# A change to a kernel

A Trainium2 kernel in raw Bass. Each change is traced through the code before it is run; then its result is given, and at the end why.

## The inputs

From the reference program:

~~~python
kernel_name = 'mk_decoder_postln_d4_seqx_r4_11e1e7'
~~~

The reference program's inputs, by name, type and shape:

~~~text
x: float32 [2, 1024, 256]
ctx_1024: float32 [2, 77, 256]
mask_S2_ik0: int32 [77]
mask_BxS2_bf0: bool [2, 77]
mask_Bx1xSxS2_ik1: int32 [2, 1, 1024, 77]
L0_attn_w_i: float32 [256]
L0_attn_w_f: float32 [256]
L0_attn_w_h: float32 [256]
L0_xattn_qkv_w: float32 [768, 256]
L0_xattn_proj_w: float32 [256, 256]
L0_xattn_proj_b: float32 [256]
L0_ffn_W_exp: float32 [256, 1024]
L0_ffn_b_exp: float32 [1024]
L0_ffn_up_weights: float32 [10, 512, 2, 2]
L0_ffn_up_bias: float32 [1024]
L0_ffn_down_weights: float32 [10, 512, 2, 2]
L0_ffn_W_con: float32 [1024, 256]
L0_ffn_b_con: float32 [256]
L0_ffn_down_bias: float32 [256]
L1_attn_Wq: float32 [256, 256]
L1_attn_bq: float32 [256]
L1_attn_Wk: float32 [256, 256]
L1_attn_bk: float32 [256]
L1_attn_Wv: float32 [256, 256]
L1_attn_bv: float32 [256]
L1_attn_Wo: float32 [256, 256]
L1_attn_bo: float32 [256]
L1_xattn_Wq: float32 [256, 256]
L1_xattn_Wk: float32 [256, 256]
L1_xattn_Wv: float32 [256, 256]
L1_xattn_Wo: float32 [256, 256]
L1_ffn_Wr: float32 [256, 8]
L1_ffn_Wg: float32 [8, 256, 512]
L1_ffn_Wu: float32 [8, 256, 512]
L1_ffn_Wd: float32 [8, 512, 256]
L1_ffn_Sg: float32 [256, 512]
L1_ffn_Su: float32 [256, 512]
L1_ffn_Sd: float32 [512, 256]
L2_attn_Wq: float32 [16, 16]
L2_attn_Wk: float32 [16, 16]
L2_attn_Wv: float32 [16, 16]
L2_attn_W_out: float32 [256, 256]
L2_attn_b_out: float32 [256]
L2_xattn_Wq: float32 [256, 64]
L2_xattn_bq: float32 [64]
L2_xattn_Wk: float32 [256, 64]
L2_xattn_bk: float32 [64]
L2_ffn_gate_W: float32 [256, 8]
L2_ffn_W1: float32 [8, 256, 128]
L2_ffn_b1: float32 [8, 128]
L2_ffn_W2: float32 [8, 128, 256]
L2_ffn_b2: float32 [8, 256]
L2_ffn_Ws1: float32 [256, 128]
L2_ffn_bs1: float32 [128]
L2_ffn_Ws2: float32 [128, 256]
L2_ffn_bs2: float32 [256]
L2_ffn_route_scale: float32 []
L3_attn_Wq: float32 [256, 256]
L3_attn_Wk: float32 [256, 256]
L3_attn_Wv: float32 [256, 256]
L3_attn_Wo: float32 [256, 256]
L3_xattn_Wq: float32 [256, 256]
L3_xattn_Wk: float32 [256, 256]
L3_xattn_Wv: float32 [256, 256]
L3_xattn_Wo: float32 [256, 256]
L3_ffn_router_w: float32 [256, 16]
L3_ffn_router_b: float32 [16]
L3_ffn_w1: float32 [16, 256, 512]
L3_ffn_b1: float32 [16, 512]
L3_ffn_w2: float32 [16, 512, 256]
L3_ffn_b2: float32 [16, 256]
~~~

## The kernel

This version passes the check below. Parts that the changes do not touch are left out, as marked.

~~~python
from contextlib import ExitStack
import concourse.bass as bass
from concourse import mybir
F32 = mybir.dt.float32
F32R = mybir.dt.float32r
BF16 = mybir.dt.bfloat16
I32 = mybir.dt.int32
U8 = mybir.dt.uint8
U32 = mybir.dt.uint32
ALU = mybir.AluOpType
ACT = mybir.ActivationFunctionType
AX = mybir.AxisListType
P = 128
D = 256
KT = D // P
NB = 2
S = 1024
T = NB * S
NT = T // P
CH = 512
NCH = T // CH
M = 77
# ... lines 23 to 41 left out
def sems(nc, names):
    return named(**{n: nc.alloc_semaphore(f"{n}_{tag()}") for n in names.split()})
def sbuf(nc, st, name, shape, dt=F32):
    return st.enter_context(nc.sbuf_tensor(f"{name}_{tag()}", shape, dt))
def sbuf_right(nc, st, name, shape, dt=F32):
    return st.enter_context(nc.sbuf_tensor(f"{name}_{tag()}", shape, dt, side="right"))
def psum(nc, st, name, shape, dt=F32):
    return st.enter_context(nc.psum_tensor(f"{name}_{tag()}", shape, dt))
def over(ap, n):
    return ap.unsqueeze(1).broadcast_to([ap.shape[0], n, ap.shape[1]])
def last(ap, n):
    return ap.unsqueeze(2).broadcast_to([ap.shape[0], ap.shape[1], n])
def constants(nc, env, st, dram):
    s = sems(nc, "ident_cleared cleared ident_shaped minus_shaped shaped x0 x1 x2 x3 pad_loaded")
# ... lines 56 to 59 left out
    def load_x(sp, i):
        k, b = i // NB, i % NB
        sp.dma_start(env.xT[:, k, b * S:(b + 1) * S], dram.xT[k * P:(k + 1) * P, b * S:(b + 1) * S]).then_inc(x_in[i], 16)
# ... lines 63 to 112 left out
def attention_front(nc, env, st, dram, w_count, folded=False):
# ... lines 114 to 119 left out
    s = sems(nc, "bias_ready bv_loaded cleared folds folded filled hi_kept lowered keys_opened0 keys_opened1 queries_opened0 queries_opened1")
# ... lines 121 to 125 left out
    def load(sp):
# ... lines 127 to 129 left out
        if bv is not None:
# ... lines 131 to 142 left out
    def project(pe, bank, i, stored, freed):
# ... lines 144 to 148 left out
        pe.wait_ge(stored, (i // 2 + 1) * CH // P)
        if freed:
            pe.wait_ge(s.lowered, freed)
        if folded:
            if i == 0:
                pe.wait_ge(s.folded, 1)
            pe.matmul(bank, env.fold[:, :], env.xT[:, 0, cols], start=True, stop=True, skip_group_check=True).then_inc(s.filled, 1)
            return
        for kt in range(KT):
            mm = pe.matmul(bank, env.w3[:, 1 - which, kt, 0:P], env.xT[:, kt, cols], start=(kt == 0), stop=(kt == KT - 1),
                           skip_group_check=True)
        mm.then_inc(s.filled, 1)
    def keep(act, bank, i, stored):
# ... lines 162 to 164 left out
        if folded and which:
            act.wait_ge(stored, (i // 2 + 1) * CH // P)
            act.activation(parts[:, 1, 0, cols], env.xT[:, 0, cols], ACT.Copy).then_inc(s.hi_kept, 1)
            return
        act.wait_ge(s.filled, i // 2 + 1 if folded else i + 1)
        act.activation(parts[:, which, 0, cols], bank, ACT.Identity, bias=bias[:, 1 - which, 0:1]).then_inc(s.hi_kept, 1)
    def lower(dve, bank, i):
        which, cols = at(i)
        dve.wait_ge(s.hi_kept, i + 1)
        if folded and which:
            dve.tensor_tensor(parts[:, 1, 1, cols], env.xT[:, 0, cols], parts[:, 1, 0, cols].bitcast(F32), ALU.subtract).then_inc(s.lowered, 1)
            return
        dve.scalar_tensor_tensor(out=parts[:, which, 1, cols], in0=bank, scalar=bias[:, 1 - which, 0:1],
                                 in1=parts[:, which, 0, cols].bitcast(F32), op0=ALU.add, op1=ALU.subtract).then_inc(s.lowered, 1)
# ... lines 179 to 199 left out
def plain_front(nc, env, st, w_count):
    dense = sbuf_right(nc, st, "dense", [P, 2, S])
    first = sbuf_right(nc, st, "first", [P, 2, S])
    s = sems(nc, "cleared filled kept ones_set keys_opened0 keys_opened1 queries_opened0 queries_opened1")
# ... lines 204 to 211 left out
    def project(pe, bank, i, stored, freed):
# ... lines 213 to 215 left out
        pe.wait_ge(stored, (i // 2 + 1) * CH // P)
        if freed:
            pe.wait_ge(s.kept, freed)
        for kt in range(KT):
            mm = pe.matmul(bank, env.w3[:, 1 - which, kt, 0:P], env.xT[:, kt, cols], start=(kt == 0), stop=(kt == KT - 1),
                           skip_group_check=True)
        mm.then_inc(s.filled, 1)
    def keep(act, bank, i, stored):
        which, cols = at(i)
        act.wait_ge(s.filled, i + 1)
# ... lines 226 to 246 left out
                 keep=staticmethod(keep), lower=None, copy=staticmethod(copy), copy_keys=staticmethod(copy_keys),
                 copy_queries=staticmethod(copy_queries), await_copies=staticmethod(await_copies))
def row_norm(nc, env, products, rows=None, kept=True, ahead=None, masks=None, route=None, front=None):
    extra = 1 if route or front else 0
    RING = 4 if kept else 6 - extra
# ... lines 252 to 259 stand in the diff
        tr_ps = psum(nc, st, "tr_ps", [P, TRING, CH])
        z = sbuf(nc, st, "z", [P, ZRING, D]) if kept else None
        stat = sbuf(nc, st, "stat", [P, 2, 6])
        mv = sbuf(nc, st, "mv", [P, NT, 2])
        std = sbuf(nc, st, "std", [P, NT])
        rstd = sbuf(nc, st, "rstd", [P, NT])
        shift = sbuf(nc, st, "shift", [P, NT])
# ... lines 267 to 270 left out
        if ahead or route:
            @block.sync
            def _(sp):
                if route:
                    sp.dma_start(env.wr[:, :, 0:route.E], route.Wr).then_inc(s.router_loaded, 16)
                    if route.b is not None:
                        sp.dma_start(env.rb[:, 0:route.E], route.b.partition_broadcast(P)).then_inc(s.bias_loaded, 16)
# ... lines 278 to 283 left out
                if route and route.b is not None:
                    sp.wait_ge(s.bias_loaded, 16)
# ... lines 286 to 293 left out
        def tokens(t):
            return rows(t) if rows else slice(t * P, (t + 1) * P)
# ... lines 296 to 298 left out
        def _(pe):
            def turn(t):
                pe.wait_ge(s.normed, t + 1)
                if t >= TRING:
                    pe.wait_ge(s.stored, t - TRING + 1)
                for k in range(KT):
                    mm = pe.transpose(tr_ps[:, t % TRING, k * P:(k + 1) * P], env.x[:, t, k * P:(k + 1) * P], env.ident[:, :])
                mm.then_inc(s.spun, 1)
            def score(t):
                if t == 0:
                    pe.wait_ge(s.router_loaded, 16)
                pe.wait_ge(s.stored, t + 1)
# ... lines 311 to 317 stand in the diff
                    i = (10, 12, 14, 17).index(n)
                    front.project(pe, front_ps[:, :], i, s.stored, i)
            for t in range(NT):
                if t >= RING:
                    pe.wait_ge(s.summed if kept else s.normed, t - RING + 1)
                mm = products(pe, t, y_ps[:, t % RING, 0:D], kept)
                if not kept:
                    for k in range(KT):
                        mm = pe.matmul(y_ps[:, t % RING, k * P:(k + 1) * P], env.xT[:, k, tokens(t)], env.ident[:, :],
                                       start=False, stop=True, skip_group_check=True)
                mm.then_inc(s.y_ready, 1)
                if t >= LAG:
                    turn(t - LAG)
                first_projection(t)
                if route and t >= LAG + 3:
                    score(t - LAG - 3)
            for t in range(NT - LAG, NT):
                turn(t)
                first_projection(t + LAG)
                if route:
                    score(t - 3)
            for t in range(NT - 3 if route else NT, NT):
                score(t)
        @block.vector
        def _(dve):
            def add(t):
                dve.wait_ge(s.y_ready, t + 1)
                if kept:
                    if t >= ZRING:
                        dve.wait_ge(s.normed, t - ZRING + 1)
                    dve.tensor_tensor(z[:, t % ZRING, :], y_ps[:, t % RING, 0:D], env.x[:, t, :], ALU.add).then_inc(s.summed, 1)
            def measure(t):
                dve.wait_ge(s.stated, t + 1)
                dve.bn_aggr(mv[:, t, :], stat[:, t % 2, :]).then_inc(s.measured, 1)
            def invert(q):
                dve.wait_ge(s.rooted, q + 1)
                dve.reciprocal(rstd[:, 2 * q:2 * q + 2], std[:, 2 * q:2 * q + 2]).then_inc(s.inverted, 1)
            def offset(q):
# ... lines 356 to 361 stand in the diff
                if closing:
                    invert(t // 2 - 1)
                if t:
                    measure(t - 1)
                if kept:
                    dve.wait_ge(s.summed, t + 1)
                if t >= 2:
                    dve.wait_ge(s.measured, t - 1)
                dve.bn_stats(stat[:, t % 2, :], summed_rows(t)).then_inc(s.stated, 1)
                if closing:
# ... lines 372 to 383 stand in the diff
        def _(act):
            def store(t):
                act.wait_ge(s.spun, t + 1)
                act.activation(env.xT[:, :, tokens(t)], tr_ps[:, t % TRING, 0:D].rearrange("p (k n) -> p k n", k=KT), ACT.Copy)\
                   .then_inc(s.stored, 1)
            def root(q):
                act.wait_ge(s.measured, 2 * q + 2)
                act.activation(std[:, 2 * q:2 * q + 2], mv[:, 2 * q:2 * q + 2, 1], ACT.Sqrt, bias=env.eps[:, 0:1]).then_inc(s.rooted, 1)
            def normalise(t):
                act.activation(env.x[:, t, :], summed_rows(t), ACT.Identity, bias=shift[:, t:t + 1], scale=rstd[:, t:t + 1])\
                   .then_inc(s.normed, 1)
# ... lines 395 to 397 left out
            for q in range(NT // 2):
                act.wait_ge(s.shifted, q + 1)
# ... lines 400 to 403 left out
                if front and q in (3, 4, 5, 7):
                    front.keep(act, front_ps[:, :], (3, 4, 5, 7).index(q), s.stored)
# ... lines 406 to 417 left out
def folding(nc, env, st, dram, fold, begin):
# ... lines 419 to 432 left out
    A = psum(nc, st, "A", [P, NB8, D])
    B = psum(nc, st, "B", [P, NB8, D])
    s = sems(nc, "coef_u0 coef_u1 coef_u2 coef_d0 coef_d1 coef_d2 coef_d3 coef_d4 coef_d5 u_step d_step up_loaded down_loaded up_bias_loaded marked up_spread down_spread "
# ... lines 436 to 493 left out
    def marks(dve):
# ... lines 495 to 497 left out
        dve.tensor_reduce(seeds[:, 0, :], by_low.rearrange("p a j -> p j a"), AX.X, ALU.add).then_inc(s.marked, 1)
        dve.tensor_reduce(spots[:, 0, :], by_low, AX.X, ALU.add).then_inc(s.marked, 1)
        dve.tensor_reduce(seeds[:, 1, :], by_high, AX.X, ALU.add).then_inc(s.marked, 1)
        dve.tensor_reduce(spots[:, 1, :], by_high.rearrange("p c i -> p i c"), AX.X, ALU.add).then_inc(s.marked, 1)
        dve.wait_ge(s.marked, 4)
    def chain(eng, n):
        high, down = n in (1, 2), n // 2
        y, tmp = small[:, down], part[:, down]
        step, done = (s.d_step, s.down_spread) if down else (s.u_step, s.up_spread)
        eng.tensor_copy(y, over(seeds[:, int(high), :], NB8)).then_inc(step, 1)
        for t in range(STEPS):
# ... lines 509 to 519 left out
            for x in range(2):
                eng.tensor_tensor(pairs(tmp, x), pairs(y, 1 - x), pairs(par, x), ALU.mult).then_inc(step, 1)
            eng.wait_ge(step, steps_done(i) - 2)
            eng.tensor_tensor(y, y, own, ALU.mult).then_inc(step, 1)
# ... lines 524 to 535 left out
        eng.tensor_tensor(to, a, b, ALU.mult).then_inc(done, 1)
        eng.wait_ge(done, n % 2 + 1)
# ... lines 538 to 611 left out
def min_gru(nc, env, dram, weights, fold, ahead, first):
    with ExitStack() as st:
# ... lines 614 to 616 left out
        s = sems(nc, "loaded negated abs_done exp_done ln_done relu_done soft_done diff_done gates_done half_done sig_done "
                         "top_done v_done scanned")
        with ExitStack() as inner:
# ... lines 620 to 642 left out
            def _(act):
# ... lines 644 to 654 left out
                def exponents(n):
                    act.wait_ge(s.abs_done, 2 * (n + 1))
                    act.activation(mag[:, n % 2], mag[:, n % 2], ACT.Exp, scale=-1.0).then_inc(s.exp_done, 1)
# ... lines 658 to 660 left out
                def gates(n):
# ... lines 662 to 665 left out
                    act.activation(low[:, z, :], env.xT[:, k, b * S:(b + 1) * S], ACT.Sigmoid, scale=w["h"][:, k:k + 1]).then_inc(s.sig_done, 1)
# ... lines 667 to 697 left out
            def _(dve):
                beside.marks(dve)
                dve.wait_ge(s.loaded, 48)
                for g in "fi":
                    dve.tensor_scalar(neg[g][:, :], w[g][:, :], -1.0, None, ALU.mult).then_inc(s.negated, 1)
                def soften(n):
# ... lines 704 to 708 left out
                    dve.tensor_tensor(diff[:, n, :], relu[:, z, 0, :], relu[:, z, 1, :], ALU.subtract).then_inc(s.diff_done, 1)
# ... lines 710 to 714 left out
                def scan(n):
# ... lines 716 to 722 left out
                    dve.tensor_tensor(hid[:, z, :], hid[:, z, :], gate[:, z, 1, :], ALU.mult).then_inc(s.v_done, 1)
                    dve.wait_ge(s.v_done, n + 1)
                    dve.wait_ge(s.gates_done, 2 * n + 2)
                    dve.tensor_tensor_scan(h_out[:, k, b * S:(b + 1) * S], gate[:, z, 0, :], hid[:, z, :], 0.0,
                                           ALU.mult, ALU.add).then_inc(s.scanned, 1)
# ... lines 728 to 742 left out
def wide_cross(nc, env, dram, loaded):
# ... lines 744 to 746 left out
    QT = HT // 2
    UNITS = NT // QT
    wkT, wq, wvT = env.w3[:, 0], env.w3[:, 1], env.w3[:, 2]
    with ExitStack() as st:
# ... lines 751 to 757 left out
        sc = sbuf(nc, st, "sc", [P, 2, QT, M])
        rowmax = sbuf(nc, st, "rowmax", [P, UNITS, QT])
# ... lines 760 to 903 left out
        row_norm(nc, env, proj, rows=rows, kept=False)
# ... lines 905 to 1014 left out
def stacked_attention(nc, env, dram, kind, scale, w_count, front, ahead=None):
    TL = S // P
    HALVES = S // CH
# ... lines 1018 to 1021 left out
    LAG = 2
# ... lines 1023 to 1032 left out
    biased = "bv" in dram
# ... lines 1034 to 1085 left out
    with ExitStack() as st:
# ... lines 1087 to 1089 left out
        with ExitStack() as inner:
# ... lines 1091 to 1120 left out
            def filled(key):
# ... lines 1122 to 1519 left out
        row_norm(nc, env, project, ahead=ahead)
def self_attention(nc, env, dram, kind, scale, w_count, front, ahead=None, masks=None):
    TL = S // P
    HALVES = S // CH
# ... lines 1524 to 1527 left out
    LAG = 2
# ... lines 1529 to 1535 left out
    biased = "bv" in dram
# ... lines 1537 to 1586 left out
    with ExitStack() as st:
# ... lines 1588 to 1590 left out
        with ExitStack() as inner:
# ... lines 1592 to 1621 left out
            def filled(key):
# ... lines 1623 to 1962 left out
        row_norm(nc, env, project, ahead=ahead, masks=masks)
def cross_attention(nc, env, dram, kind, hd, scale, weights, w_count, mask=None, ahead=None, route=None, split=None, early=None):
    G = HD // hd
# ... lines 1966 to 1970 left out
    HALVES = S // CH
# ... lines 1972 to 1987 left out
    with ExitStack() as st:
        wo = sbuf(nc, st, "wo", [P, KT, D]) if G == 1 else None
        o = sbuf(nc, st, "o", [P, KT, T])
        with ExitStack() as inner:
# ... lines 1992 to 2162 left out
            def _(act):
# ... lines 2164 to 2184 left out
                for g in range(N):
                    b = units[g][0]
                    for h in range(HALVES):
# ... lines 2188 to 2190 left out
                        for p in range(2):
                            act.wait_ge(s.s_ready, 2 * hc + p + 1)
                            to, ins = prob[:, hc % 2, 2 * p:2 * p + 2, :], st_ps[0:M, 2 * p:2 * p + 2, :]
# ... lines 2194 to 2202 left out
            def _(dve):
# ... lines 2204 to 2214 left out
                def evacuate(g, h, gg):
# ... lines 2216 to 2227 left out
                    done = g * HALVES + h if G == 2 else g // 2 * HALVES + h
# ... lines 2229 to 2289 left out
def dense_moe(nc, env, dram, E, topk, split, ahead, opening):
# ... lines 2291 to 2296 left out
    with ExitStack() as st:
        y = sbuf(nc, st, "y", [P, KT, T])
        y_bias = sbuf(nc, st, "y_bias", [P, KT])
        with ExitStack() as inner:
# ... lines 2301 to 2305 left out
            sc = sbuf(nc, inner, "sc", [P, NT, E])
            e_id = sbuf(nc, inner, "e_id", [P, E])
            top = sbuf(nc, inner, "top", [P, NT, 8])
            topi = sbuf(nc, inner, "topi", [P, NT, 8], U32)
            idf = sbuf(nc, inner, "idf", [P, NT, topk])
            eq = sbuf(nc, inner, "eq", [P, NT, topk, E])
            g = sbuf(nc, inner, "g", [P, NT, topk])
            total = sbuf(nc, inner, "total", [P, NT])
# ... lines 2314 to 2321 left out
            g_ready = (s.g_ready0, s.g_ready1)
            hid_ps = psum(nc, inner, "hid_ps", [P, R, CH])
            y_ps = psum(nc, inner, "y_ps", [P, HV, KT, CH])
            logits = env.logits[:, 0:NT * E].rearrange("p (t e) -> p t e", e=E)
# ... lines 2326 to 2422 left out
            def _(dve):
                done = [0]
                def link(ins):
                    done[0] += 1
                    ins.then_inc(s.chain, 1)
                    dve.wait_ge(s.chain, done[0])
# ... lines 2429 to 2439 left out
                for t in range(NT):
                    ins = dve.max(top[:, t, :], sc[:, t, :])
# ... lines 2442 to 2444 left out
                for t in range(NT):
                    ins = dve.max_index(topi[:, t, :], top[:, t, :], sc[:, t, :])
# ... lines 2447 to 2462 left out
                for m in range(TURNS):
# ... lines 2464 to 2467 left out
                    for f in range(NF):
# ... lines 2469 to 2472 left out
                        else:
                            dve.wait_ge(g_ready[q % 2], 16 * (q // 2 + 1))
                        up = lift[:, n % R, :]
                        dve.tensor_tensor(up, up, gate[:, q % 2, f, half * CH:(half + 1) * CH], ALU.mult).then_inc(s.gated, 1)
# ... lines 2477 to 2479 left out
                        dve.tensor_tensor(hid_lo[:, half, f, :], up, hid_hi[:, half, f, :].bitcast(F32), ALU.subtract).then_inc(s.mul_done, 1)
# ... lines 2481 to 2488 left out
def routed_moe(nc, env, dram, E, K, F, glu, shared, out=None, ahead=None, front=None, early=None):
# ... lines 2490 to 2496 left out
    biased = not glu
# ... lines 2498 to 2513 left out
    with ExitStack() as st:
        z = sbuf(nc, st, "z", [P, NT, D])
        b2 = sbuf(nc, st, "b2", [E, D])
        sc = env.wide[:, 4 * KT * P:4 * KT * P + NT * E].rearrange("p (t e) -> p t e", t=NT) if biased else sbuf(nc, st, "sc", [P, NT, E])
        rowmax = sbuf(nc, st, "rowmax", [P, NT])
        top = sbuf(nc, st, "top", [P, NT, 8])
        topi = sbuf(nc, st, "topi", [P, NT, 8], U32)
        total = sbuf(nc, st, "total", [P, NT])
        g = sbuf(nc, st, "g", [P, NT, K])
        idf = sbuf(nc, st, "idf", [P, NT, K])
# ... lines 2524 to 2583 left out
        s = sems(nc, "loaded filled rows_stored chain acted sel_ready ranked marked placed weighted listed sources_ready "
# ... lines 2585 to 2590 left out
        stored = (s.stored0, s.stored1, s.stored2, s.stored3)
# ... lines 2592 to 2612 left out
        def _(sp):
# ... lines 2614 to 2628 left out
            for r in range(4):
                sp.wait_ge(stored[r], 16 * len(range(r, NBLK, 4)))
# ... lines 2631 to 2641 left out
            if out is not None:
                for n, u in enumerate(finishing):
                    these = slice(u * PAIR, (u + 1) * PAIR)
                    sp.wait_ge(s.normed, PAIR * (n + 1))
# ... lines 2646 to 2648 left out
        def _(pool):
            def iota(out, pattern, base, step):
                pool.iota(out, pattern, base=base, channel_multiplier=step, allow_small_or_imprecise_dtypes=True).then_inc(s.filled, 1)
# ... lines 2652 to 2658 left out
            pool.memset(fresh[:, :, :], 1.0).then_inc(s.filled, 1)
            pool.wait_ge(s.filled, 8)
            pool.memset(fresh[:, :, 0:1], 0.0).then_inc(s.filled, 1)
# ... lines 2662 to 2670 left out
            for j in range(NBLK):
# ... lines 2672 to 2676 left out
                pool.indirect_dma_start(out=yk, out_offset=bass.IndirectOffsetOnAxis(ap=dst[:, j:j + 1], axis=0),
                                        in_=yb[:, j % 4, :], in_offset=None).then_inc(stored[j % 4], 16)
# ... lines 2679 to 2682 left out
        def _(pe):
# ... lines 2684 to 2689 left out
            def shared_up(c):
                for f in range(NF):
# ... lines 2692 to 2694 left out
                    for a in range(NW):
                        for k in range(KT):
                            mm = pe.matmul(A[:, n % 2 * 2 + a, :], up_w(sw, a, k, f), env.xT[:, k, c * CH:(c + 1) * CH],
# ... lines 2698 to 2714 left out
            pe.matmul(C[:, 1, 0:TE], env.after[:, :], flat, start=True, stop=True).then_inc(s.ranked, 1)
# ... lines 2716 to 2765 left out
            def drop(j):
                if biased:
# ... lines 2768 to 2784 left out
            for j in range(NBLK):
# ... lines 2786 to 2788 left out
                if biased and j < 2:
                    turn_gates(j)
                if j:
                    drop(j - 1)
                    if biased and 0 <= j - 2 < NT:
# ... lines 2794 to 2808 left out
            for t in range(NT if out is None else 0):
                pe.wait_ge(s.normed, t + 1)
                if t >= 2:
                    pe.wait_ge(s.kept, t - 1)
                for k in range(KT):
                    mm = pe.transpose(B[:, t % 2, k * P:(k + 1) * P], env.x[:, t, k * P:(k + 1) * P], env.ident[:, :])
                mm.then_inc(s.spun, 1)
                if front and t in (5, 6, 9, 10):
                    i = (5, 6, 9, 10).index(t)
                    front.project(pe, A[:, i, :], i, s.kept, 0)
# ... lines 2819 to 2825 stand in the diff
                    act_e.wait_ge(s.s_up, n + 1)
                    if c >= 2 and f == 0:
                        act_e.wait_ge(s.z_ready, (c - 1) * (CH // P))
                    act_e.activation(act[:, c % 2, f, :], A[:, n % 2 * 2, :], ACT.Silu).then_inc(s.s_act, 1)
            def turn(j):
                act_e.wait_ge(s.t_ready, j + 1)
                if j >= 2:
                    act_e.wait_ge(s.up_ready, j - 1)
                act_e.activation(xbT[:, j % 2].rearrange("p k n -> p (k n)"), B[:, j % 2, 0:D], ACT.Copy).then_inc(s.t_kept, 1)
            def keep(u):
                for t in range(u * PAIR, (u + 1) * PAIR):
                    act_e.wait_ge(s.spun, t + 1)
                    act_e.activation(env.xT[:, :, t * P:(t + 1) * P], B[:, t % 2, 0:D].rearrange("p (k n) -> p k n", k=KT), ACT.Copy)\
                         .then_inc(s.kept, 1)
            def raise_down(j):
                act_e.wait_ge(w_ready[j % WB], 16 * (j // WB + 1))
                if j >= 2:
                    act_e.wait_ge(s.down_done, j - 1)
                act_e.activation(down_hi[:, j % 2, :], down_rows(j), ACT.Copy).then_inc(s.down_high, 1)
            if biased:
                raise_down(0)
            turn(0)
            for j in range(NBLK):
                if j + 1 < NBLK:
                    turn(j + 1)
                act_e.wait_ge(s.up_ready, j + 1)
                if glu:
                    if j >= 2:
                        act_e.wait_ge(s.hid_ready, j - 1)
                    else:
                        act_e.wait_ge(s.s_hid, NCH * NF)
                    act_e.activation(act[:, j % 2, :, 0:TB], A[:, j % 2 * 2, :].rearrange("p (f n) -> p f n", f=NF), ACT.Silu).then_inc(s.act_ready, 1)
                else:
                    if j >= 2:
                        act_e.wait_ge(s.hid_low, j - 1)
                    for f in range(NF):
                        a = act_e.activation(hid[:, j % 2, f, 0:TB], A[:, j % 2 * 2, f * TB:(f + 1) * TB], ACT.Gelu,
# ... lines 2863 to 2866 left out
                    if j < 2:
                        act_e.wait_ge(s.gT_ready, j + 1)
                        for a in range(2):
                            at = j * (T // 2) + a * CH
                            kept = act_e.activation(gT[:, at:at + CH], A[0:E, 1 + 2 * a, :], ACT.Copy)
                        kept.then_inc(s.gT_kept, 1)
                    part = j - (NBLK - 4)
                    if part >= 0:
                        if part == 0:
                            act_e.wait_ge(s.g_ready, 1)
                            act_e.wait_ge(s.down_done, NBLK - WB + 2)
                        for n in range(part * len(blended_at) // 4, (part + 1) * len(blended_at) // 4):
                            tile = list(blended_at)[n]
                            for k in range(K):
                                a = act_e.activation(diag[:, n, k, :], env.ident[:, :], ACT.Copy, scale=g[:, tile, k:k + 1])
                        a.then_inc(s.scaled, 1)
            def finish(n):
                u = finishing[n]
                act_e.wait_ge(s.shifted, n + 1)
                for t in range(u * PAIR, (u + 1) * PAIR):
                    act_e.activation(env.x[:, t, :], sums(t), ACT.Identity, bias=shift[:, t:t + 1], scale=rstd[:, t:t + 1]).then_inc(s.normed, 1)
            if front and front.folded:
                front.keep_fold(act_e, A[:, 3, 0:P])
            for n, u in enumerate(finishing):
                these = slice(u * PAIR, (u + 1) * PAIR)
                act_e.wait_ge(s.measured, (n + 1) * PAIR)
                act_e.activation(std[:, these], mv[:, these, 1], ACT.Sqrt, bias=env.eps[:, 0:1]).then_inc(s.rooted, 1)
                if n:
                    finish(n - 1)
                if n >= 2 and out is None:
                    keep(n - 2)
                if front and n >= 4:
                    front.keep(act_e, A[:, n - 4, :], n - 4, s.kept)
            finish(NU2 - 1)
            if out is None:
# ... lines 2902 to 2904 left out
        def _(dve):
            done = [0]
            def link(ins):
                done[0] += 1
                ins.then_inc(s.chain, 1)
                dve.wait_ge(s.chain, done[0])
            def glu_up(c):
                for f in range(NF):
                    n = c * NF + f
                    dve.wait_ge(s.s_act, n + 1)
                    if c >= 2 and f == 0:
                        dve.wait_ge(s.z_ready, (c - 1) * (CH // P))
# ... lines 2917 to 2944 stand in the diff
            link(dve.tensor_tensor_scan(upto[:, :, :].rearrange("p e t -> p (e t)"), fresh[:, :, :].rearrange("p e t -> p (e t)"),
                                        C[:, 0, 0:TE], 0.0, ALU.mult, ALU.add))
            link(dve.tensor_scalar(cnt_i[:, :], upto[:, :, NT - 1], float(TB - 1), None, ALU.add))
            link(dve.tensor_scalar(cnt_i[:, :], cnt_i[:, :], -TB, None, ALU.bitwise_and))
            link(dve.tensor_copy(cnt[:, :], cnt_i[:, :]))
            link(dve.tensor_tensor_scan(end[:, :], env.ones[:, 0:E], cnt[:, :], 0.0, ALU.mult, ALU.add))
            link(dve.tensor_tensor(begin[:, :], end[:, :], cnt[:, :], ALU.subtract))
            link(dve.tensor_scalar(past[:, :], end[:, :], blk[:, 0:1], None, ALU.is_le))
            link(dve.tensor_reduce(owner_f[:, :], past[:, :], AX.X, ALU.add))
            dve.tensor_scalar(owner[:, :], owner_f[:, :], float(E - 1), None, ALU.min).then_inc(s.owner_ready, 1)
            link(dve.tensor_tensor(upto[:, :, :], upto[:, :, :], C[:, 1, 0:TE].rearrange("p (e t) -> p e t", e=E), ALU.add))
            link(dve.tensor_tensor(upto[:, :, :], upto[:, :, :], last(begin[:, :], NT), ALU.add))
            link(dve.tensor_tensor(prod[:, :, :, :], eq[:, :, :, :],
                                   upto[:, :, :].rearrange("p e t -> p t e").unsqueeze(2).broadcast_to([P, NT, K, E]), ALU.mult))
            link(dve.tensor_reduce(slot_f[:, :, :], prod[:, :, :, :], AX.X, ALU.add))
# ... lines 2960 to 2966 left out
            for k in range(K):
                dve.tensor_tensor(in_home[:, k], over(home[:, k, :], NBLK), homes_n[:, 0], ALU.is_equal).then_inc(s.marked, 1)
                dve.tensor_tensor(in_lane[:, k], over(lane[:, k, :], TB), lanes_n[:, 0], ALU.is_equal).then_inc(s.placed, 1)
                dve.wait_ge(s.marked, k + 1)
                dve.tensor_tensor(named_home[:, k], in_home[:, k], over(token[:, :], NBLK), ALU.mult).then_inc(s.weighted, 1)
            dve.wait_ge(s.listed, 1)
            found = B[:, 1, 0:K * NBLK].rearrange("p (k n) -> p k n", k=K)
            link(dve.tensor_reduce(who[:, :], found.rearrange("p k n -> p n k"), AX.X, ALU.add))
            link(dve.tensor_scalar(hit[:, :, :], found, 0.0, None, ALU.is_gt))
            dve.tensor_scalar(src[:, :], who[:, :], -1.0, 0.0, ALU.add, ALU.max).then_inc(s.sources_ready, 1)
            link(dve.tensor_tensor(hit[:, :, :], hit[:, :, :], last(choice[:, :], NBLK), ALU.mult))
            link(dve.tensor_scalar(none[:, :], who[:, :], 0.0, None, ALU.is_equal))
            link(dve.tensor_tensor(none[:, :], none[:, :], spare[:, :], ALU.mult))
            link(dve.scalar_tensor_tensor(out=none[:, :], in0=who[:, :], scalar=float(K), in1=none[:, :], op0=ALU.mult, op1=ALU.add))
# ... lines 2981 to 2989 stand in the diff
                dve.tensor_reduce(dense[:, :, :], prod[:, :, :, :].rearrange("p t k e -> p t e k"), AX.X, ALU.add).then_inc(s.dense_ready, 1)
            def settle(t):
                dve.wait_ge(s.z_ready, t + 1)
                dve.tensor_tensor(z[:, t, :], C[:, spot[("z", t)] % 2, 0:D], env.x[:, t, :], ALU.add).then_inc(s.z_added, 1)
            for c in range(NCH if shared else 0):
# ... lines 2995 to 2998 left out
            def hold(j):
                dve.wait_ge(s.down_done, j + 1)
                if j >= 4:
                    dve.wait_ge(stored[j % 4], 16 * (j // 4))
                dve.tensor_copy(yb[:, j % 4, :], C[:, spot[("drop", j)] % 2, 0:D]).then_inc(s.y_kept, 1)
            def lower_down(j):
                dve.wait_ge(s.down_high, j + 1)
                dve.tensor_tensor(down_lo[:, j % 2, :], down_rows(j), down_hi[:, j % 2, :].bitcast(F32), ALU.subtract).then_inc(s.down_low, 1)
            def part_hid(j):
# ... lines 3008 to 3012 left out
                dve.tensor_tensor(hid_lo[:, j % 2], hid[:, j % 2], hid_hi[:, j % 2].bitcast(F32), ALU.subtract).then_inc(s.hid_low, 1)
            if biased:
                lower_down(0)
            for j in range(NBLK):
                if biased:
# ... lines 3018 to 3020 left out
                if glu:
# ... lines 3022 to 3024 left out
                    dve.tensor_tensor(hid[:, j % 2, :, 0:TB], act[:, j % 2, :, 0:TB],
                                      A[:, j % 2 * 2 + 1, :].rearrange("p (f n) -> p f n", f=NF), ALU.mult).then_inc(s.hid_ready, 1)
                if j:
                    hold(j - 1)
                    if biased and 0 <= j - 2 < NT:
                        settle(j - 2)
            hold(NBLK - 1)
            def offset(n):
                these = slice(finishing[n] * PAIR, (finishing[n] + 1) * PAIR)
                dve.wait_ge(s.rooted, n + 1)
                dve.reciprocal(rstd[:, these], std[:, these]).then_inc(s.inverted, 1)
                dve.wait_ge(s.inverted, n + 1)
                dve.scalar_tensor_tensor(out=shift[:, these], in0=mv[:, these, 0], scalar=-1.0, in1=rstd[:, these],
                                         op0=ALU.mult, op1=ALU.mult).then_inc(s.shifted, 1)
            mixed = 0
            for n, u in enumerate(finishing):
# ... lines 3041 to 3043 left out
                else:
                    dve.wait_ge(got[u], 16)
                    for k in range(K):
                        for t in tiles:
                            dve.scalar_tensor_tensor(out=z[:, t, :], in0=rows_of(u)[:, t % PAIR, k, :], scalar=g[:, t, k:k + 1], in1=z[:, t, :],
                                                     op0=ALU.mult, op1=ALU.add).then_inc(s.mixed, 1)
# ... lines 3050 to 3055 left out
                for t in tiles:
                    dve.bn_aggr(mv[:, t, :], stat[:, t, :]).then_inc(s.measured, 1)
# ... lines 3058 to 3062 left out
def decoder(nc, d, out, stages=STAGES):
# ... lines 3064 to 3067 left out
    with ExitStack() as st:
        env = named(
            w_ready=nc.alloc_semaphore("w_ready"), wide=sbuf(nc, st, "wide", [P, d["L1x_W"].shape[1]]), pad_dram=d["pad_mask"],
            pad_qk=sbuf(nc, st, "pad_qk", [P, NB, M], BF16), pad_kq=sbuf(nc, st, "pad_kq", [M, NB, 1]), sel16=sbuf(nc, st, "sel16", [P, HU]), sel8=sbuf(nc, st, "sel8", [P, HU]),
            rows_dram=d["rows_dram"], ys_dram=d["ys_dram"],
            xT=sbuf(nc, st, "xT", [P, KT, T]), x=sbuf(nc, st, "x", [P, NT, D]), ctxT=sbuf(nc, st, "ctxT", [P, KT, NB * M]),
            ident=sbuf(nc, st, "ident", [P, P]), identb=sbuf(nc, st, "identb", [P, P], BF16),
            wr=sbuf(nc, st, "wr", [P, KT, 16]), rb=sbuf(nc, st, "rb", [P, 16]),
            eps=sbuf(nc, st, "eps", [P, 1]), ones=sbuf(nc, st, "ones", [P, P]), after=sbuf(nc, st, "after", [P, P]),
            causal_wide=sbuf(nc, st, "causal_wide", [P, CH], BF16), causal_kq=sbuf(nc, st, "causal_kq", [P, P], BF16),
            window_qk=sbuf(nc, st, "window_qk", [P, WINQ], BF16), window_kq=sbuf(nc, st, "window_kq", [P, WINQ], BF16))
        env.causal_qk = env.causal_wide[:, CH - P:]
# ... lines 3080 to 3085 stand in the diff
                    sp.dma_start(env.w3[:, i], d[prefix + n].rearrange("(k p) n -> p k n", p=P)).then_inc(env.w_ready, 16)
            return load
        def shared_weights(prefix):
            def load(sp):
                for i, n in enumerate(("Wq", "Wk", "Wv")):
                    sp.dma_start(env.w3[:, i, 0, 0:P], d[prefix + n]).then_inc(env.w_ready, 16)
# ... lines 3092 to 3112 left out
        def first_attentions(front, right):
            stacked_attention(nc, env, group("L1a_"), "causal", float(HD ** -0.5), 48, front, ahead=cross_weights("L1x_", env.wide[:, :]))
            right.close()
        def first_routed(right):
            with ExitStack() as ws:
# ... lines 3118 to 3121 left out
                cross_attention(nc, env, group("L1x_"), "xcausal", HD, float(HD ** -0.5), env.wide[:, :], 64,
                                route=named(Wr=d["L1f_Wr"], E=8, b=None), early=load)
# ... lines 3124 to 3127 left out
        def routed_and_middle_attentions():
            wx = env.wide[:, 0:d["L2x_W"].shape[1]]
# ... lines 3130 to 3134 left out
            with ExitStack() as ws:
                split = expert_split(nc, ws, group("L2f_"), 3, 3, 128)
                with nc.cleanup_on_exit():
                    cross_attention(nc, env, group("L2x_"), "xpad", HD // 2, float(8 ** -0.5), wx, 128, mask,
                                    route=named(Wr=d["L2f_Wr"].rearrange("(k p) n -> p k n", p=P), E=8, b=None), split=split)
                front = dense_moe(nc, env, group("L2f_"), 8, 2, split, weights_of("L3a_"), lambda: plain_front(nc, env, right, 176))
            last_attentions(front, right)
        def last_attentions(front, right):
            with ExitStack() as ms:
# ... lines 3144 to 3146 left out
                def masks(st):
                    raw_qk = sbuf(nc, st, "raw_qk", [P, NB, S // P, M], I32)
                    raw_kq = sbuf(nc, st, "raw_kq", [M, NB, S], I32)
                    s = sems(nc, "qk_loaded kq_loaded")
# ... lines 3151 to 3156 left out
                    def make(pool):
                        pool.wait_ge(s.qk_loaded, 16 * NB)
                        pool.tensor_scalar(seen_qk[:, :, :, :], raw_qk[:, :, :, :], 0, NEG, ALU.is_equal, ALU.mult)
                        pool.wait_ge(s.kq_loaded, 16 * NB)
                        pool.tensor_scalar(seen_kq[:, :, :], raw_kq[:, :, :], 0, NEG, ALU.is_equal, ALU.mult)
# ... lines 3162 to 3165 left out
                cross_attention(nc, env, group("L3x_"), "xmask", HD, float(HD ** -0.5), wx[:, :], 192, mask,
                                route=named(Wr=d["L3f_Wr"], E=16, b=d["L3f_router_b"]))
# ... lines 3168 to 3284 left out
~~~

## The check

Each version is built for the chip and then run in the instruction-level simulator with its race detector on. The run must end, and the outputs must be finite and agree with the reference within bounds. A version can fail by a data race, a semaphore race, a deadlock, NaN or inf, wrong values, a read of memory that it has not written, or a refusal by the build. The simulator fills memory that was never written with NaN and refuses most reads of bytes that still belong to an earlier tile.

## Change 1, to the kernel above

~~~diff
--- before.py
+++ after.py
@@ -252,8 +252,9 @@
     TRING = 8 - RING - extra
     ZRING = 8
     LAG = 5
+    ranked = route is not None and route.b is not None
     with ExitStack() as st:
-        s = sems(nc, "y_ready summed stated measured rooted inverted shifted normed spun stored router_loaded bias_loaded logits_ready")
+        s = sems(nc, "y_ready summed stated measured rooted inverted shifted normed spun stored router_loaded bias_loaded logits_ready biased topped")
         log_ps = psum(nc, st, "log_ps", [P, CH]) if route else None
         front_ps = psum(nc, st, "front_ps", [P, CH]) if front else None
         y_ps = psum(nc, st, "y_ps", [P, RING, CH])
@@ -311,7 +312,7 @@
                 for k in range(KT):
                     mm = pe.matmul(log_ps[:, t * route.E:(t + 1) * route.E], env.xT[:, k, tokens(t)], env.wr[:, k, 0:route.E],
                                    start=(k == 0), stop=(k == KT - 1), skip_group_check=True)
-                if t == NT - 1:
+                if ranked or t == NT - 1:
                     mm.then_inc(s.logits_ready, 1)
             def first_projection(n):
                 if front and n in (10, 12, 14, 17):
@@ -356,6 +357,16 @@
                 dve.wait_ge(s.inverted, q + 1)
                 dve.scalar_tensor_tensor(out=shift[:, 2 * q:2 * q + 2], in0=mv[:, 2 * q:2 * q + 2, 0], scalar=-1.0,
                                          in1=rstd[:, 2 * q:2 * q + 2], op0=ALU.mult, op1=ALU.mult).then_inc(s.shifted, 1)
+            def rank(t):
+                tile = env.logits[:, t * route.E:(t + 1) * route.E]
+                if t == 0:
+                    dve.wait_ge(s.bias_loaded, 16)
+                dve.wait_ge(s.logits_ready, t + 1)
+                dve.tensor_tensor(tile, log_ps[:, t * route.E:(t + 1) * route.E], env.rb[:, 0:route.E], ALU.add).then_inc(s.biased, 1)
+                dve.wait_ge(s.biased, t + 1)
+                dve.max(env.top[:, t, :], tile).then_inc(s.topped, 1)
+                dve.wait_ge(s.topped, t + 1)
+                dve.max_index(env.topi[:, t, :], env.top[:, t, :], tile)
             for t in range(NT):
                 add(t)
                 closing = t % 2 and t >= 3
@@ -372,12 +383,16 @@
                     offset(t // 2 - 1)
                 if front and front.lower and t in (11, 13, 15):
                     front.lower(dve, front_ps[:, :], (11, 13, 15).index(t))
+                if ranked and t >= LAG + 4:
+                    rank(t - LAG - 4)
             measure(NT - 1)
             invert(NT // 2 - 1)
             offset(NT // 2 - 1)
             if front and front.lower:
                 front.lower(dve, front_ps[:, :], 3)
-            if route:
+            for t in range(NT - LAG - 4 if ranked else NT, NT):
+                rank(t)
+            if route and not ranked:
                 dve.wait_ge(s.logits_ready, 1)
                 dve.tensor_copy(env.logits[:, 0:NT * route.E], log_ps[:, 0:NT * route.E])
         @block.scalar
@@ -2819,7 +2834,8 @@
         @block.scalar
         def _(act_e):
             act_e.wait_ge(s.chain, 3)
-            act_e.activation(sc[:, :, :], sc[:, :, :], ACT.Exp).then_inc(s.acted, 1)
+            raised = g if biased else sc
+            act_e.activation(raised[:, :, :], raised[:, :, :], ACT.Exp).then_inc(s.acted, 1)
             if shared:
                 for n in range(NCH * NF):
                     c, f = n // NF, n % NF
@@ -2917,28 +2933,31 @@
                     dve.tensor_tensor(hid[:, c % 2, f, :], act[:, c % 2, f, :], A[:, n % 2 * 2 + 1, :], ALU.mult).then_inc(s.s_hid, 1)
             logits = env.logits[:, 0:NT * E].rearrange("p (t e) -> p t e", e=E)
             if biased:
-                link(dve.tensor_tensor(sc[:, :, :], logits, over(env.rb[:, 0:E], NT), ALU.add))
+                dve.wait_ge(s.filled, 9)
+                link(dve.tensor_copy(idf[:, :, :], env.topi[:, :, 0:K]))
             else:
                 link(dve.tensor_copy(sc[:, :, :], logits))
-            link(dve.tensor_reduce(rowmax[:, :], sc[:, :, :], AX.X, ALU.max))
-            link(dve.tensor_tensor(sc[:, :, :], sc[:, :, :], last(rowmax[:, :], E), ALU.subtract))
-            dve.wait_ge(s.acted, 1)
-            for t in range(NT):
-                ins = dve.max(top[:, t, :], sc[:, t, :])
-                done[0] += 1
-                ins.then_inc(s.chain, 1)
-            dve.wait_ge(s.chain, done[0])
-            for t in range(NT):
-                ins = dve.max_index(topi[:, t, :], top[:, t, :], sc[:, t, :])
-                done[0] += 1
-                ins.then_inc(s.chain, 1)
-            dve.wait_ge(s.chain, done[0])
-            dve.wait_ge(s.filled, 9)
-            link(dve.tensor_copy(idf[:, :, :], topi[:, :, 0:K]))
+                link(dve.tensor_reduce(rowmax[:, :], sc[:, :, :], AX.X, ALU.max))
+                link(dve.tensor_tensor(sc[:, :, :], sc[:, :, :], last(rowmax[:, :], E), ALU.subtract))
+                dve.wait_ge(s.acted, 1)
+                for t in range(NT):
+                    ins = dve.max(top[:, t, :], sc[:, t, :])
+                    done[0] += 1
+                    ins.then_inc(s.chain, 1)
+                dve.wait_ge(s.chain, done[0])
+                for t in range(NT):
+                    ins = dve.max_index(topi[:, t, :], top[:, t, :], sc[:, t, :])
+                    done[0] += 1
+                    ins.then_inc(s.chain, 1)
+                dve.wait_ge(s.chain, done[0])
+                dve.wait_ge(s.filled, 9)
+                link(dve.tensor_copy(idf[:, :, :], topi[:, :, 0:K]))
             link(dve.tensor_tensor(eq[:, :, :, :], idf[:, :, :].unsqueeze(3).broadcast_to([P, NT, K, E]),
                                    e_id[:, :].unsqueeze(1).unsqueeze(1).broadcast_to([P, NT, K, E]), ALU.is_equal))
             dve.tensor_reduce(sel[:, :, :].rearrange("p e t -> p t e"), eq[:, :, :, :].rearrange("p t k e -> p t e k"),
                               AX.X, ALU.add).then_inc(s.sel_ready, 1)
+            if biased:
+                link(dve.tensor_tensor(g[:, :, :], env.top[:, :, 0:K], last(env.top[:, :, 0], K), ALU.subtract))
             if shared:
                 glu_up(0)
             dve.wait_ge(s.ranked, 1)
@@ -2981,9 +3000,12 @@
             link(dve.tensor_reduce(who[:, :], hit[:, :, :].rearrange("p k n -> p n k"), AX.X, ALU.add))
             dve.scalar_tensor_tensor(out=dst[:, :], in0=who[:, :], scalar=float(-K), in1=none[:, :], op0=ALU.add, op1=ALU.add)\
                .then_inc(s.lists_ready, 1)
-            link(dve.tensor_reduce(total[:, :], top[:, :, 0:K], AX.X, ALU.add))
+            chosen = g[:, :, :] if biased else top[:, :, 0:K]
+            if biased:
+                dve.wait_ge(s.acted, 1)
+            link(dve.tensor_reduce(total[:, :], chosen, AX.X, ALU.add))
             link(dve.reciprocal(total[:, :], total[:, :]))
-            dve.tensor_tensor(g[:, :, :], top[:, :, 0:K], last(total[:, :], K), ALU.mult).then_inc(s.g_ready, 1)
+            dve.tensor_tensor(g[:, :, :], chosen, last(total[:, :], K), ALU.mult).then_inc(s.g_ready, 1)
             dve.wait_ge(s.g_ready, 1)
             if biased:
                 link(dve.tensor_tensor(prod[:, :, :, :], eq[:, :, :, :], g[:, :, :].unsqueeze(3).broadcast_to([P, NT, K, E]), ALU.mult))
@@ -3080,6 +3102,9 @@
         env.w3 = env.wide[:, 0:3 * KT * D].rearrange("p (a k n) -> p a k n", a=3, k=KT)
         env.fold = env.w3[:, 0, 1, 0:P]
         env.logits = env.wide[:, 3 * KT * D:3 * KT * D + NT * 16]
+        ranks_at = 3 * KT * D + NT * 16
+        env.top = env.wide[:, ranks_at:ranks_at + NT * 8].rearrange("p (t n) -> p t n", n=8)
+        env.topi = env.wide[:, ranks_at + NT * 8:ranks_at + 2 * NT * 8].bitcast(U32).rearrange("p (t n) -> p t n", n=8)
         def weights_of(prefix):
             def load(sp):
                 for i, n in enumerate(("Wq", "Wk", "Wv")):
~~~

### Trace

1. Hunks in the diff's order.
- row_norm head: adds `ranked` and the semaphores `biased` and `topped`.
- `score`: every tile now increments `logits_ready` when ranked.
- DVE of row_norm: new `rank(t)` reads `log_ps` and `env.rb`, and writes `env.logits`, `env.top`, `env.topi`.
- DVE loop and tail: `rank(t - LAG - 4)` inside the loop, the remainder after it; the old bulk copy runs only when not ranked.
- routed_moe ACT: Exp works on `g` when biased, else on `sc`.
- routed_moe DVE head: the biased path copies `env.topi` to `idf` and forms `g` from `env.top`; the old search stays for the other path.
- routed_moe totals: `chosen` is `g` or `top`, with a wait on `acted`.
- decoder: `env.top` and `env.topi` are views of `env.wide` after the logits.

2. Which call is ranked? Only L3x passes a bias: `route=named(Wr=d["L3f_Wr"], E=16, b=d["L3f_router_b"])`. L1x has `b=None` and L2x gives `b=None`. So E = 16, NT = 16, and `log_ps` uses 256 of 512 fp32 columns, all in one bank.

3. Ranges of the new views. 3·KT·D = 1536; logits take 1536 to 1792, `env.top` 1792 to 1920, `env.topi` 1920 to 2048. The width of `env.wide` is `d["L1x_W"].shape[1]`, not printed; it must already reach 1792. Whether it reaches 2048, and who else uses columns 1792 to 2048, cannot be settled from the printed lines.

4. Operands of `rank`. The add takes one PSUM input and one SBUF input, which the Trainium skill's PSUM page allows (at most one PSUM tensor input on VectorE). `dve.max` reads a [P,16] tile and writes 8 values; `max_index` writes U32. These keep the shapes the old search used per token tile. `env.rb` is loaded by the sync DMA with `bias_loaded`, and `rank(0)` waits 16 on it.

5. Same-engine dependences in `rank`. The add increments `biased`, and `dve.wait_ge(s.biased, t + 1)` precedes the max. The max increments `topped`, and a wait for t+1 precedes `max_index`. Both semaphores have a single incrementer in program order: t = 0 gives 1, t = 7 gives 8, t = 15 gives 16. `max_index` itself has no increment; its result is read in routed_moe, a different block, and the lines between the blocks are left out.

6. Trips of `rank`. In the loop, t = 9 calls rank(0) and t = 15 calls rank(6). The tail runs `range(7, 16)`, so rank(7) to rank(15). All 16 tiles are covered once.

7. Could the new wait on `logits_ready` deadlock? For rank(0) at DVE iteration 9, PE must finish score(0), issued at PE iteration 8 since `score(t - LAG - 3)` gives 0 there. Before that PE does turn(3), needing `normed` 4, which needs `shifted` 2, from offset(1) at DVE iteration 5. Iteration 8's products need at most `normed` or `summed` for an earlier tile. Nothing there needs DVE past iteration 9. For rank(6) at iteration 15, score(6) stands at PE iteration 14, with turn(9) needing `normed` 10, so offset(4), at DVE iteration 11. In the tail, rank(15) follows offset(7), which is the last thing PE's turn(15) needs. No cycle.

8. Does anything separate the DVE read in rank(r) from PE's next write into the same bank? The read is `log_ps[:, t * route.E:(t + 1) * route.E]` and the write in `score` goes to the same `log_ps`, one [P, CH] fp32 tile, which is 2 KiB and therefore one bank on all four quadrants. Before the change, DVE waited for `logits_ready`, which only the last score incremented, so all writes preceded the one read. Now take r = 0. The read waits for `logits_ready` ≥ 1, that is score(0) only. score(1) writes columns 16 to 31 at PE iteration 9.

9. What must PE pass before score(1)? It passes products(9), turn(4) with `normed` 5, and `pe.wait_ge(s.stored, t + 1)` with value 2. `normed` 5 belongs to q = 2, needing `shifted` 3, from offset(2) at DVE iteration 7. That is earlier than rank(0) at iteration 9, so it gives no ordering after the read. `score` waits on neither `biased` nor `topped`. In the other direction, DVE at iteration 9 needs PE's `y_ready` for tile 9, which PE posts before score(1), not after it. Neither order holds.

10. Middle and last trips. rank(6) at iteration 15 meets score(7) at PE iteration 15: turn(10) needs q = 5, `shifted` 6, offset(5) at DVE iteration 13, again before the read. In the tail, rank(7) waits for `logits_ready` 8 while PE may run scores 8 to 15, held only by `stored`, which does not depend on `rank`. The pair is unordered for 15 tiles.

11. Do disjoint columns excuse it? The Trainium skill's PSUM page says a TensorE write and a VectorE read of one bank × quadrant at once raise a collision even at disjoint columns, and tells authors to guard by bank and quadrant, not address. Both accesses span 128 partitions, so quadrants do not separate them. The fault stands as a bank conflict. The accumulation is not harmed separately: `start=(k == 0)` clears bits, not data, and each two-matmul group finishes before the next begins.

12. routed_moe `chain` count. The biased path increments once for `idf`, once for `eq`, once for the `g` subtraction; the `sel` reduction increments `sel_ready`. So `act_e.wait_ge(s.chain, 3)` opens after `g` is written, and Exp works on finished values.

13. Reads of `g` afterwards. DVE waits `acted` 1 before `total`, and writes `g` last with `g_ready`. The `filled` 9 wait moved ahead of `idf`, still before `e_id` is read. `last(env.top[:, :, 0], K)` is [P, NT, K], matching `g`.

14. Values. Exp of top minus the first top, divided by the sum over K, equals the former selected softmax ratio. The removed `sc` work has no printed reader on the biased path.

15. Weighing. The routing arithmetic, the trips and the `chain` count hold. The unseen width and sharing of `env.wide` remain open. The fault the printed lines show is the PE write of `log_ps` for tile r+1 against the DVE read for tile r, with no semaphore between them; it depends on a bank-level check noticing the pair. The forecast is a PSUM bank conflict reported as a data race.

Verdict before the run: it fails with a data race (chance of passing: 36 in 100).

### Result

The version failed with a data race.

~~~text
PsumBankConflict: PSUM bank conflict (core 0): DVE READ(log_ps_875) and the earlier PE WRITE(log_ps_875) both use PSUM bank 0, partitions 0-31, and nothing orders them: the earlier instruction is PE instruction #8173 and engine DVE is only synchronized with PE instructions through #8163.
Prior Instruction I-25643 :  PE Matmult out=[dt.float32@log_ps_875_set+32:[[512, 128], [1, 16]]] in=[dt.float32@wr_11_set+16:[[32, 128], [1, 16]], dt.float32@xT_6_set+2304:[[4096, 128], [1, 128]]] start_tensor_calc=False stop_tensor_calc=True tile_size=(128, 128) tile_position=(0, 0)  update:S[logits_ready_872]++1
Current Instruction I-25826 : DVE TensorTensor wait:S[logits_ready_872]>=1 out=[dt.float32@wide_1_set+1536:[[2054, 128], [1, 16]]] in=[dt.float32@log_ps_875_set:[[512, 128], [1, 16]], dt.float32@rb_12_set:[[16, 128], [1, 16]]] op=AluOpType.add  update:S[biased_873]++1
~~~

## Trying a fix

Steps 8 to 11 found this. PE #8173 writes `log_ps` at +32, tile 2's score, while DVE's `rank(0)` reads tile 0 of that bank, synchronized only through #8163. `score(t)` must wait for `biased` t; more banks are unavailable, since `RING`, `TRING` and `extra` total eight.

~~~diff
--- before.py
+++ after.py
@@ -309,4 +309,6 @@
                 if t == 0:
                     pe.wait_ge(s.router_loaded, 16)
+                if ranked and t:
+                    pe.wait_ge(s.biased, t)
                 pe.wait_ge(s.stored, t + 1)
                 for k in range(KT):
~~~

`biased` t is raised when the read of tile t-1 completes, so every later write is ordered. `score(i - 8)` needs `rank(i - 9)`, in DVE iteration i, whose `y_ready` PE has already posted; `score(8)` needs `offset(7)`. A deadlock is possible only if left-out stores precede the roots too closely. The message gives `wide` 2054 columns, so the views fit, but other users of columns 1792 to 2048 remain unseen. Passing is more likely than not. Chance of passing: 77 in 100.

The patched version passed the check.

The pass confirms that holding `score(t)` until `biased` t orders each PE write after the DVE reads; the patched version was not run on a chip. It cures the fault and gives up the overlap of one tile's matmuls with the previous tile's add. "more banks are unavailable" is false: the eight are only divided that way, and a smaller `TRING` would free one. With scores alternating between two banks, `score(t)` would need only `biased` t-1. The forecast's deadlock doubt rested on left-out lines; none occurred.

## Why change 1 failed

Two engines that use one PSUM bank and quadrant need an order between their accesses, even at disjoint columns; the rule is on the Trainium skill's PSUM page. Before the change, the last score made the only `logits_ready` increment, so every write preceded the one bulk copy.

A chip would be harmed if the two overlap: the page measured TensorE-write against VectorE-read as `PSUM_COLLISION`, status 1004, with wrong data read. This kernel was not run there.

The trace in hindsight. The forecast before the first run was right. Steps 8 to 11 decided it. The trace followed `score(1)`; the message names a matmul of `score(2)`, the same fault one tile later.

Step 10 has one false phrase, scores 8 to 15 "held only by `stored`". They also sit behind turns 11 to 15, which wait for `normed` 12 to 16. Its conclusion survives, since `offset(7)` precedes `rank(7)`. Step 13 says that the `filled` 9 wait "moved ahead of `idf`"; it already stood directly before that copy, so nothing changed there and the step's conclusion holds.

Step 3 rested on an unprinted width. The message shows rows of 2054, so columns to 2048 fit; that no other use of them spoils the result follows only from the patched version passing. Step 15's doubt whether a bank-level check sees the pair is settled: it does.

To carry over. When one wait at the end of a series of matmuls into one PSUM bank is split into a wait per tile, check that every PE write to the same bank and quadrant that a read's wait does not cover is ordered after that read, even where the columns differ.
